# A change to a kernel

A Trainium2 kernel in Tile. Each change is traced through the code before it is run; then its result is given, and at the end why.

## The reference

~~~python
import numpy as np
import jax
import jax.numpy as jnp
def _softmax(x, axis=-1):
    return jax.nn.softmax(x, axis=axis)
def _gelu(x):
    return jax.nn.gelu(x, approximate=True)
def _silu(x):
    return jax.nn.silu(x)
def _sigmoid(x):
    return jax.nn.sigmoid(x)
def _layernorm(x, axis=-1, eps=1e-05):
    m = jnp.mean(x, axis=axis, keepdims=True)
    v = jnp.var(x, axis=axis, keepdims=True)
    return (x - m) / jnp.sqrt(v + eps)
def _scatter_add(tgt, idx, src, axis=0):
    return tgt.at[idx].add(src)
def _segment_sum(src, seg, n):
    return jax.ops.segment_sum(src, seg, n)
kernel_name = 'mk_seq_preln_d1_jaxref_r4_da95c1'
def setup_inputs(seed: int=0):
    np.random.seed(seed)
    _w = jnp.asarray
    def _L0_attn_setup():
        import jax, jax.numpy as jnp
        import numpy as np
        B, S, D = (4, 512, 256)
        key = jax.random.key(seed)
        k1, k2, k3, k4 = jax.random.split(key, 4)
        x = jax.random.normal(k1, (B, S, D), dtype=jnp.float32)
        Qw = jax.random.normal(k2, (D, D), dtype=jnp.float32) / 40
        Kw = jax.random.normal(k3, (D, D), dtype=jnp.float32) / 40
        Vw = jax.random.normal(k4, (D, D), dtype=jnp.float32) / 40
        return {'x': x, 'Qw': Qw, 'Kw': Kw, 'Vw': Vw}
    _L0_attn_in = _L0_attn_setup()
    def _L0_ffn_setup():
        import jax, jax.numpy as jnp
        import numpy as np
        D_IN, D_H, D_OUT = (256, 256, 256)
        D_MOE = 1024
        N_EXPERTS = 8
        TOP_K = 2
        key = jax.random.key(seed)
        ks = jax.random.split(key, 10)
        s = lambda d: 1.0 / np.sqrt(d)
        x = jax.random.normal(ks[0], (2, 512, D_IN), dtype=jnp.float32)
        W_in = jax.random.normal(ks[1], (D_IN, D_H), dtype=jnp.float32) * s(D_IN)
        b_in = jnp.zeros((D_H,), jnp.float32)
        W_gate = jax.random.normal(ks[2], (D_H, N_EXPERTS), dtype=jnp.float32) * s(D_H)
        b_gate = jnp.zeros((N_EXPERTS,), jnp.float32)
        W1 = jax.random.normal(ks[3], (N_EXPERTS, D_H, D_MOE), dtype=jnp.float32) * s(D_H)
        b1 = jnp.zeros((N_EXPERTS, D_MOE), jnp.float32)
        W2 = jax.random.normal(ks[4], (N_EXPERTS, D_MOE, D_H), dtype=jnp.float32) * s(D_MOE)
        b2 = jnp.zeros((N_EXPERTS, D_H), jnp.float32)
        W_out = jax.random.normal(ks[5], (D_H, D_OUT), dtype=jnp.float32) * s(D_H)
        b_out = jnp.zeros((D_OUT,), jnp.float32)
        return {'x': x, 'W_in': W_in, 'b_in': b_in, 'W_gate': W_gate, 'b_gate': b_gate, 'W1': W1, 'b1': b1, 'W2': W2, 'b2': b2, 'W_out': W_out, 'b_out': b_out}
    _L0_ffn_in = _L0_ffn_setup()
    _d = {'L0_attn_x': _L0_attn_in['x'], 'L0_attn_Qw': _L0_attn_in['Qw'], 'L0_attn_Kw': _L0_attn_in['Kw'], 'L0_attn_Vw': _L0_attn_in['Vw'], 'L0_ffn_W_in': _L0_ffn_in['W_in'], 'L0_ffn_b_in': _L0_ffn_in['b_in'], 'L0_ffn_W_gate': _L0_ffn_in['W_gate'], 'L0_ffn_b_gate': _L0_ffn_in['b_gate'], 'L0_ffn_W1': _L0_ffn_in['W1'], 'L0_ffn_b1': _L0_ffn_in['b1'], 'L0_ffn_W2': _L0_ffn_in['W2'], 'L0_ffn_b2': _L0_ffn_in['b2'], 'L0_ffn_W_out': _L0_ffn_in['W_out'], 'L0_ffn_b_out': _L0_ffn_in['b_out']}
    _x0 = _d['L0_attn_x']
    _d['L0_attn_x'] = jax.random.normal(jax.random.fold_in(jax.random.key(seed), 1), (1, 4096, 256), dtype=_x0.dtype)
    del _x0
    return _d
def reference(L0_attn_x, L0_attn_Qw, L0_attn_Kw, L0_attn_Vw, L0_ffn_W_in, L0_ffn_b_in, L0_ffn_W_gate, L0_ffn_b_gate, L0_ffn_W1, L0_ffn_b1, L0_ffn_W2, L0_ffn_b2, L0_ffn_W_out, L0_ffn_b_out):
    def _L0_attn_ref(x, Qw, Kw, Vw):
        import jax, jax.numpy as jnp
        import numpy as np
        B, S, D = (4, 512, 256)
        Q = x @ Qw
        K = x @ Kw
        V = x @ Vw
        d = x.shape[-1]
        S_len = x.shape[-2]
        mask = jnp.where(jnp.tril(jnp.ones((S_len, S_len), dtype=x.dtype)) == 0, -jnp.inf, 0.0).astype(x.dtype)
        scores = jnp.einsum('bqd,bkd->bqk', Q, K) / jnp.sqrt(jnp.asarray(d, x.dtype))
        scores = scores + mask
        attn = jax.nn.softmax(scores, axis=-1)
        return jnp.einsum('bqk,bkd->bqd', attn, V)
    def _L0_ffn_ref(x, W_in, b_in, W_gate, b_gate, W1, b1, W2, b2, W_out, b_out):
        import jax, jax.numpy as jnp
        import numpy as np
        D_IN, D_H, D_OUT = (256, 256, 256)
        D_MOE = 1024
        N_EXPERTS = 8
        TOP_K = 2
        B, S, _ = x.shape
        h = x @ W_in + b_in
        t = h.reshape(B * S, -1)
        logits = t @ W_gate + b_gate
        probs = jax.nn.softmax(logits, axis=-1)
        topv, topi = jax.lax.top_k(probs, TOP_K)
        topv = topv / jnp.sum(topv, axis=-1, keepdims=True)
        route = jnp.zeros_like(probs).at[jnp.arange(t.shape[0])[:, None], topi].set(topv)
        mid = jax.nn.relu(jnp.einsum('nd,edh->neh', t, W1) + b1)
        eout = jnp.einsum('neh,ehd->ned', mid, W2) + b2
        moe_out = jnp.einsum('ne,ned->nd', route, eout)
        out = moe_out.reshape(B, S, -1) @ W_out + b_out
        return out
    x = L0_attn_x
    x = x + _L0_attn_ref(_layernorm(x, axis=-1), L0_attn_Qw, L0_attn_Kw, L0_attn_Vw)
    x = x + _L0_ffn_ref(_layernorm(x, axis=-1), L0_ffn_W_in, L0_ffn_b_in, L0_ffn_W_gate, L0_ffn_b_gate, L0_ffn_W1, L0_ffn_b1, L0_ffn_W2, L0_ffn_b2, L0_ffn_W_out, L0_ffn_b_out)
    return x
_drawn_inputs = setup_inputs
def setup_inputs(seed=0):
    import zlib
    import numpy as np
    out = dict(_drawn_inputs(seed))
    spreads = {'L0_ffn_b_in': (0.0, 0.1),
     'L0_ffn_b_gate': (0.0, 0.1),
     'L0_ffn_b1': (0.0, 0.1),
     'L0_ffn_b2': (0.0, 0.1),
     'L0_ffn_b_out': (0.0, 0.1)}
    factors = {}
    for name, (base, spread) in spreads.items():
        noise = np.random.default_rng([zlib.crc32(name.encode()), seed]).standard_normal(out[name].shape)
        drawn = base * np.exp(spread * noise) if base else spread * noise
        out[name] = jnp.asarray(drawn.astype(out[name].dtype))
    for name, factor in factors.items():
        out[name] = (out[name] * factor).astype(out[name].dtype)
    return out
~~~

## The kernel

This version passes the check below. Parts that the changes do not touch are left out, as marked.

~~~python
from contextlib import ExitStack
from functools import partial
import concourse.bass as bass
import concourse.tile as tile
from concourse import mybir
from concourse.bass import ds, ts
from concourse.masks import make_identity, make_upper_triangular
from concourse._compat import with_exitstack
F32 = mybir.dt.float32
I32 = mybir.dt.int32
AF = mybir.ActivationFunctionType
ALU = mybir.AluOpType
AX = mybir.AxisListType
SP = mybir.EngineType.SP
P = 128
EPS = 1e-5
MASKED = -1e38
TB = 512
QB = 256
NS = 24
SB = 256
SH = 128
SQR = 64
TOPK = 2
LINE = 16
SQ = 32
LATE = 2
USUAL = 6
CALM = 4
TURNED = (4, 2)
KT = VT = 8
@with_exitstack
def preln_attention_moe_kernel(
# ... lines 34 to 37 left out
    Kw: bass.AP,
    Vw: bass.AP,
    W_in: bass.AP,
    b_in: bass.AP,
# ... lines 42 to 50 left out
):
    nc = tc.nc
    _, S, D = x.shape
    NE, _, FF = W1.shape
    NT = S // P
    NB = S // TB
    TPB = TB // P
    ND = D // P
    NF = FF // P
    QSCALE = 1.0 / D**0.5
    R = S + SB
    assert TOPK * LATE * TB // NE >= SB
    REST = TOPK * S - SB
    NBLK = (REST - NE * (SB - SQR)) // SB
    NHALF = (REST - NE * (SH - SQR)) // SH - NBLK * (SB // SH)
    NPAIR = ((REST - NE) // SQR + NE - (NBLK * SB + NHALF * SH) // SQR + 1) // 2
    NONE = TOPK * S
    NFULL = -((NE * (SB - 1) - TOPK * (S - LATE * TB)) // SB)
    SU = SB // P
    xs = x.rearrange("o (b t p) d -> (o b) p t d", t=TPB, p=P)
    outs = out.rearrange("o (n p) d -> (o n) p d", p=P)
    const = ctx.enter_context(tc.tile_pool(name="const", bufs=1))
    stream = ctx.enter_context(tc.tile_pool(name="stream", bufs=1))
    dram = ctx.enter_context(tc.tile_pool(name="dram", bufs=1, space=bass.MemoryType.DRAM))
    attn = ctx.enter_context(tc.tile_pool(name="attn", bufs=1))
    psum = ctx.enter_context(tc.tile_pool(name="psum", bufs=1, space=bass.MemoryType.PSUM))
    def ps_mm(name):
        return psum.tile([P, TB], F32, tag="mm", name=name, bufs=4)
    def ps_tr(name):
        return psum.tile([P, TB], F32, tag="tr", name=name, bufs=2)
    def ps_o(name):
        return psum.tile([P, TB], F32, tag="o", name=name, bufs=2)
    rows = dram.tile([TOPK * (S + P), D], F32, name="rows")
    slots = dram.tile([NE * R, LINE], I32, name="slots")
    bias1 = dram.tile([NE * P, NF], F32, name="bias1")
    parts = dram.tile([TOPK * S, D], F32, name="parts")
    zeros = const.tile([P, P], F32, tag="zeros", name="zeros")
    nc.vector.memset(zeros, 0.0)
    def warm(n, pw):
        for _ in range(n):
            done = nc.tensor.matmul(
                pw[:, :QB],
                lhsT=zeros,
                rhs=zeros.unsqueeze(1).to_broadcast([P, QB // P, P]),
                start=True,
                stop=True,
            )
            tc.keep_in_program_order(done)
    warm(5, ps_mm("warm"))
    xb = [stream.tile([P, TPB, D], F32, tag=f"x{b}", name=f"x{b}") for b in range(NB)]
    def load_square(w, name):
        t = const.tile([P, ND, w.shape[1]], F32, tag=name, name=name)
        nc.sync.dma_start(out=t, in_=w.rearrange("(c p) e -> p c e", p=P))
        return t
    def square(name):
        return attn.tile([P, ND, D], F32, tag="sq", name=name, bufs=4)
    def load_row(v, name):
        t = const.tile([P, v.shape[0]], F32, tag=name, name=name)
        nc.sync.dma_start(out=t, in_=v.partition_broadcast(P))
        return t
    kw_sb, qw_sb = square("kw"), square("qw")
    for t, w in ((kw_sb, Kw), (qw_sb, Qw)):
        nc.scalar.dma_start(out=t, in_=w.rearrange("(c p) e -> p c e", p=P))
    for j in range(TPB):
        nc.sync.dma_start(out=xb[0][:, j, :], in_=xs[0][:, j, :])
    vw_sb = load_square(Vw, "vw")
    nc.sync.dma_start(out=xb[1], in_=xs[1])
    DG = D + NE
    win_sb = const.tile([P, ND, DG], F32, tag="win", name="win")
    nc.sync.dma_start(out=win_sb[:, :, :D], in_=W_in.rearrange("(c p) e -> p c e", p=P))
    wgate_sb = load_square(W_gate, "wgate")
    NBR = NE * NF + ND
    brows = const.tile([NBR, P], F32, tag="brows", name="brows")
    nc.sync.dma_start(out=brows[: NE * NF, :], in_=b1.rearrange("e (f p) -> (e f) p", p=P))
    nc.sync.dma_start(out=brows[NE * NF :, :], in_=b_in.rearrange("(c p) -> c p", p=P))
    for b in range(2, NB):
        nc.sync.dma_start(out=xb[b], in_=xs[b])
    wout_sb = load_square(W_out, "wout")
    bgate_bc = load_row(b_gate, "bgate")
    bin_bc = load_row(b_in, "bin")
    bout_bc = load_row(b_out, "bout")
    ident = const.tile([P, P], F32, tag="ident", name="ident")
    make_identity(nc, ident)
    mask = const.tile([P, P], F32, tag="mask", name="mask")
    nc.gpsimd.memset(mask, 0.0)
    nc.gpsimd.affine_select(
        out=mask,
        in_=mask,
        compare_op=ALU.is_ge,
        fill=MASKED,
        base=0,
        pattern=[[1, P]],
        channel_multiplier=-1,
    )
    ones = const.tile([P, P], F32, tag="ones", name="ones")
    nc.gpsimd.memset(ones, 1.0)
    half = const.tile([P, NT], F32, tag="half", name="half")
    nc.gpsimd.memset(half, -0.5)
    def prepare_biases():
        ptb = ps_tr("pbias")
        nc.tensor.transpose(ptb[:, :NBR], brows, ident[:NBR, :NBR])
        biasT = const.tile([P, NBR], F32, tag="biasT", name="biasT")
        nc.scalar.copy(biasT, ptb[:, :NBR])
        nc.sync.dma_start(
            out=bias1.rearrange("(e p) f -> p e f", p=P),
            in_=biasT[:, : NE * NF].rearrange("p (e f) -> p e f", f=NF),
        )
        winT = piece("winT", ND, D)
        for k in range(ND):
            pt = ps_tr(f"pwin{k}")
            for c in range(ND):
                nc.tensor.transpose(pt[:, ts(c, P)], win_sb[:, c, ts(k, P)], ident)
            nc.scalar.copy(winT[:, k, :], pt[:, :D])
        for c in range(ND):
            pg = ps_o(f"pwg{c}")
            for k in range(ND):
                nc.tensor.matmul(
                    pg[:, :NE],
                    lhsT=winT[:, k, ts(c, P)],
                    rhs=wgate_sb[:, k, :],
                    start=(k == 0),
                    stop=(k == ND - 1),
                )
            nc.vector.tensor_copy(win_sb[:, c, D:], pg[:, :NE])
        binc = piece("binc", ND, P)
        nc.vector.tensor_copy(
            binc, biasT[:, NE * NF :].unsqueeze(2).to_broadcast([P, ND, P])
        )
        pg = ps_o("pbg")
        for k in range(ND):
            nc.tensor.matmul(
                pg[:, :NE],
                lhsT=binc[:, k, :],
                rhs=wgate_sb[:, k, :],
                start=(k == 0),
                stop=(k == ND - 1),
            )
        nc.vector.tensor_tensor(bgate_bc, pg[:, :NE], bgate_bc, ALU.add)
    stats = ctx.enter_context(tc.tile_pool(name="stats", bufs=4))
    lns = [
        tuple(
            const.tile([P, NT, w], F32, tag=f"ln{k}{s}", name=f"ln{k}{s}")
            for s, w in (("mv", 2), ("rstd", 1), ("shift", 1))
        )
        for k in range(2)
    ]
    def ln_stats(k, t):
        st = stats.tile([P, 6], F32, tag="bn", name=f"bn{k}_{t}")
        nc.vector.bn_stats(out=st, in_=xb[t // TPB][:, t % TPB, :])
        nc.vector.bn_aggr(out=lns[k][0][:, t, :], in_=st)
    def ln_rstd(k, b, tiles=TPB):
        s = ts(b, tiles)
        mv, rstd, _ = lns[k]
        nc.gpsimd.tensor_scalar_add(rstd[:, s, 0], mv[:, s, 1], EPS)
        nc.gpsimd.tensor_tensor(rstd[:, s, 0], rstd[:, s, 0], half[:, s], ALU.pow)
    def ln_rows(k, b, fill=None, tiles=TPB):
        mv, rstd, shift = lns[k]
        z = attn.tile([P, TPB, D], F32, tag=f"z{k}", name=f"z{k}_{b}", bufs=1)
        def shifts(n):
            s = ts(n, tiles)
            return nc.vector.scalar_tensor_tensor(
                shift[:, s, :], mv[:, s, 0:1], -1.0, rstd[:, s, :], ALU.mult, ALU.mult
            )
        def normalize(j):
            t = b * TPB + j
            return nc.vector.tensor_scalar(
                z[:, j, :], xb[b][:, j, :], rstd[:, t, :], shift[:, t, :], ALU.mult, ALU.add
            )
        todo = []
        for j in range(TPB):
            if j % tiles == 0:
                todo.append(partial(shifts, (b * TPB + j) // tiles))
            todo.append(partial(normalize, j))
        if fill is None:
            for do in todo:
                do()
        else:
            fill += todo
        return z
    def turn(k, b, z, zT, first=False):
        pts = [ps_mm(f"pz{k}_{b}_{c}") for c in range(ND)]
        some = [(c, j) for c in range(ND) for j in range(TPB)]
        for c, j in sorted(some, key=lambda cj: cj[1]) if first else some:
            done = nc.tensor.transpose(pts[c][:, ts(j, P)], z[:, j, ts(c, P)], ident)
            if first:
                tc.keep_in_program_order(done)
        for c in range(ND):
            if first and c:
                nc.scalar.copy(zT[:, c, :], pts[c])
            else:
                nc.vector.tensor_copy(zT[:, c, :], pts[c])
    def squares_todo(to, of):
        return [
            partial(nc.vector.transpose, to[ts(f, SQ)][..., ts(q, SQ)], of[ts(q, SQ)][..., ts(f, SQ)])
            for f in range(P // SQ)
            for q in range(P // SQ)
        ]
    def rows_todo(hT, h):
        return squares_todo(
            hT.rearrange("p c (u s) -> p c u s", s=P), h.rearrange("p u (c f) -> p c u f", f=P)
        )
    share = [const.tile([P, NT], F32, tag=f"share{k}", name=f"share{k}") for k in range(TOPK)]
    seen = const.tile([P, NE], F32, tag="seen0", name="seen0")
    nc.gpsimd.memset(seen, 0.0)
    def enter(b, zT, pool, behind=False):
        hr = pool.tile([P, TPB, D], F32, tag="hr", name=f"hr{b}", bufs=1)
        lg = pool.tile([P, TPB, NE], F32, tag="lg", name=f"lg{b}", bufs=2)
        for j in range(TPB):
            ph = ps_mm(f"ph{b}_{j}")
            for c in range(ND):
                done = nc.tensor.matmul(
                    ph[:, :DG],
                    lhsT=zT[:, c, ts(j, P)],
                    rhs=win_sb[:, c, :],
                    start=(c == 0),
                    stop=(c == ND - 1),
                )
                if behind:
                    tc.keep_in_program_order(done)
                    behind = False
            nc.vector.tensor_tensor(lg[:, j, :], ph[:, D:DG], bgate_bc, ALU.add)
            nc.vector.tensor_tensor(hr[:, j, :], ph[:, :D], bin_bc, ALU.add)
        for k in range(TOPK):
            put = nc.sync.dma_start(
                out=rows[ts(b, TOPK * TB), :].rearrange("(t p k) d -> p t k d", p=P, k=TOPK)[
                    :, :, k, :
                ],
                in_=hr,
            )
            if b == NB - 1:
                tc.add_to_no_dep_group("last", put.ins)
        return lg
    def route(b, lg, seen, pool, behind=False):
        def small(name, w=1):
            return pool.tile([P, TPB, w], F32, tag=name, name=f"{name}{b}", bufs=2)
        def wide(a):
            return a.to_broadcast([P, TPB, NE])
# ... lines 288 to 309 left out
        now = const.tile([P, NE], F32, tag=f"seen{b + 1}", name=f"seen{b + 1}")
        nc.vector.tensor_tensor(now, past[:, TPB - 1, :], both[:, TPB - 1, :], ALU.add)
        pk = ps_tr(f"pk{b}") if behind else ps_o(f"pk{b}")
        pkv = pk[:, : TPB * NE]
        done = nc.tensor.matmul(
            pkv, lhsT=before, rhs=both.rearrange("p t e -> p (t e)"), start=True, stop=False
        )
        if behind:
            tc.keep_in_program_order(done)
        nc.tensor.matmul(
            pkv, lhsT=ones, rhs=past.rearrange("p t e -> p (t e)"), start=False, stop=True
        )
        place = small("place", NE)
# ... lines 323 to 325 left out
        for k in range(TOPK):
            nc.vector.tensor_tensor(hot[k], hot[k], place, ALU.mult)
            at, ati = small(f"at{k}"), pool.tile(
# ... lines 329 to 332 left out
            for j in range(TPB):
                put = nc.gpsimd.indirect_dma_start(
                    out=slots,
                    out_offset=bass.IndirectOffsetOnAxis(ap=ati[:, j : j + 1], axis=0),
# ... lines 337 to 340 left out
                tc.add_to_no_dep_group("slots", put.ins)
                if b == NB - 1:
                    tc.add_to_no_dep_group("last", put.ins)
        tot = small("tot")
        nc.vector.tensor_tensor(tot, top[0], top[1], ALU.add)
        nc.vector.reciprocal(tot, tot)
        for k in range(TOPK):
            nc.vector.tensor_tensor(
                share[k][:, ts(b, TPB)], top[k][:, :, 0], tot[:, :, 0], ALU.mult
            )
        return now
    def piece(name, *shape):
        return attn.tile([P, *shape], F32, tag="s", name=name, bufs=NS)
    zT = [attn.tile([P, ND, TB], F32, tag="kt", name=f"zT{b}", bufs=KT) for b in range(NB)]
    vb = [attn.tile([P, TPB, D + 1], F32, tag="v", name=f"v{b}", bufs=VT) for b in range(NB)]
    qk_sb = attn.tile([P, ND, D], F32, tag="qk", name="qk")
    qT = {}
    def prepare_scores(between):
        wT = {}
        for name, w in (("qwT", qw_sb), ("kwT", kw_sb)):
            wT[name] = square(name)
            pt = ps_tr(f"p{name}")
            for h in range(ND):
                for c in range(ND):
                    nc.tensor.transpose(pt[:, ts(h * ND + c, P)], w[:, c, ts(h, P)], ident)
            nc.scalar.copy(wT[name].rearrange("p h d -> p (h d)"), pt)
        for c in range(ND):
            pp = ps_mm(f"pqk{c}")
            for h in range(ND):
                if c and not h:
                    between()
                done = nc.tensor.matmul(
                    pp[:, :D],
                    lhsT=wT["qwT"][:, h, ts(c, P)],
                    rhs=wT["kwT"][:, h, :],
                    start=(h == 0),
                    stop=(h == ND - 1),
                )
                tc.keep_in_program_order(done)
            nc.vector.tensor_scalar_mul(qk_sb[:, c, :], pp[:, :D], QSCALE)
    def stats0(b, tiles=TPB):
        for t in range(b * TPB, (b + 1) * TPB):
            ln_stats(0, t)
            if (t + 1) % tiles == 0:
                ln_rstd(0, t // tiles, tiles)
    def project(b):
        qT[b] = attn.tile([P, ND, TB], F32, tag="qT", name=f"qT{b}", bufs=2)
        for o in range(ND):
            pp = ps_mm(f"pq{b}_{o}")
            for c in range(ND):
                nc.tensor.matmul(
                    pp,
                    lhsT=qk_sb[:, c, ts(o, P)],
                    rhs=zT[b][:, c, :],
                    start=(c == 0),
                    stop=(c == ND - 1),
                )
            done = nc.vector.tensor_copy(qT[b][:, o, :], pp)
        return done
    def values(b):
        nc.gpsimd.memset(vb[b][:, :, D : D + 1], 1.0)
        for j in range(TPB):
            pv = ps_o(f"pv{b}_{j}")
            for c in range(ND):
                nc.tensor.matmul(
                    pv[:, :D],
                    lhsT=zT[b][:, c, ts(j, P)],
                    rhs=vw_sb[:, c, :],
                    start=(c == 0),
                    stop=(c == ND - 1),
                )
            nc.scalar.copy(vb[b][:, j, :D], pv[:, :D])
    KU = QB // P
    QPB = TB // QB
    def scores(g, fill=()):
# ... lines 416 to 418 left out
        top = attn.tile([P, QB], F32, tag="top", name=f"top{g}", bufs=2)
        for c in range(g + 1):
            ps = ps_mm(f"ps{g}_{c}")
            s = piece(f"s{g}_{c}", KU, QB)
            ss.append(s)
            for u in range(KU):
                kt = c * KU + u
                lo = u * P if c == g else 0
                for d in range(ND):
                    nc.tensor.matmul(
                        ps[:, u * QB + lo : (u + 1) * QB],
                        lhsT=zT[kt // TPB][:, d, ts(kt % TPB, P)],
                        rhs=qT[b][:, d, q * QB + lo : (q + 1) * QB],
                        start=(d == 0),
# ... lines 433 to 435 left out
            if c < g:
                nc.scalar.copy(flat, ps)
                if c == 0:
                    mx = flat
                else:
                    old = mx
                    mx = attn.tile([P, TB], F32, tag="mx", name=f"mx{g}_{c}", bufs=2)
                    done = nc.vector.tensor_tensor(mx, ps, old, ALU.max)
                    for do in fill[len(fill) * (c - 1) // parts_of : len(fill) * c // parts_of]:
                        tc.keep_in_program_order(done)
                        done = do()
                    if fill:
                        tc.keep_in_program_order(done)
                continue
            for u in range(KU):
# ... lines 451 to 454 left out
                if u + 1 < KU:
                    nc.scalar.copy(s[:, u, (u + 1) * P :], ps[:, u * QB + (u + 1) * P : (u + 1) * QB])
            if mx is None:
                nc.vector.tensor_copy(top, s[:, 0, :])
            else:
                nc.vector.tensor_tensor(top, mx[:, :QB], mx[:, QB:], ALU.max)
                nc.vector.tensor_tensor(top, top, s[:, 0, :], ALU.max)
# ... lines 462 to 465 left out
        def finish(behind=False):
            pt = ps_tr(f"pt{g}")
            for u in range(KU):
                done = nc.tensor.transpose(pt[:, ts(u, P)], top[:, ts(u, P)], ident)
                if behind:
                    tc.keep_in_program_order(done)
                    behind = False
            m = attn.tile([P, KU], F32, tag="m", name=f"m{g}", bufs=2)
            nc.vector.tensor_reduce(
                m, pt[:, :QB].rearrange("p (u k) -> p u k", k=P), AX.X, ALU.max
            )
            pm = ps_tr(f"pmax{g}")
            for u in range(KU):
                nc.tensor.transpose(pm[:, ts(u, P)], m[:, u : u + 1].to_broadcast([P, P]), ident)
            for c in range(g + 1):
                s = ss[c]
# ... lines 482 to 493 left out
    def attend(g, ss, between):
        home = ps_mm if g == NT // KU - 1 else ps_o
        po = [home(f"po{g}_{u}") for u in range(KU)]
        for c in range(g + 1):
# ... lines 498 to 509 left out
        for u in range(KU):
            t = g * KU + u
            rinv = attn.tile([P, 1], F32, tag="rinv", name=f"rinv{t}", bufs=4)
# ... lines 513 to 518 left out
    def plan(k, seen, n, size, spare, taken=None):
        def row8(name, dt=F32):
            return const.tile([P, NE], dt, tag=name + k, name=name + k)
        def table(name, *w, dt=F32):
            return const.tile([P, n, *w], dt, tag=name + k, name=name + k)
        def over_blocks(a):
            return a.unsqueeze(1).to_broadcast([P, n, NE])
# ... lines 526 to 564 left out
        total = const.tile([P, 1], I32, tag="total" + k, name="total" + k)
        nc.vector.tensor_copy(total, upto[:, NE - 1 :])
        return whose_i, base_i, now, total
    def plan_late(seen, early):
        def row8(name):
            return const.tile([P, NE], F32, tag=name + "z", name=name + "z")
        def one(name, dt=F32):
            return const.tile([P, 1], dt, tag=name + "z", name=name + "z")
        counts = const.tile([P, 2, NE], F32, tag="countz", name="countz")
# ... lines 574 to 602 left out
    def take_late():
        at = nc.values_load(
            tables["z"][1][:1, :1],
            engines=[SP],
            min_val=0,
            max_val=NE * R - SB,
            skip_runtime_bounds_check_because=sure,
        )
        where = slots[ds(at, SB), :1].rearrange("(p u) o -> p (u o)", u=SU)
        nc.sync.dma_start(out=late_slot, in_=where)
        put = nc.sync.dma_start(out=where, in_=none)
        tc.add_to_no_dep_group("last", put.ins)
    sure = "whose and base are clamped when they are computed"
    AHEAD = 3
    ALONE = AHEAD + 4
# ... lines 618 to 629 left out
    HOMES = (KT + VT) // 4
    def sets_of(item):
        return 2 if item[0] == "d" else 1
    def fetch_rows(item):
# ... lines 634 to 638 left out
        slot = const.tile([P, su], I32, tag="slot", name=f"slot_{name}", bufs=10)
# ... lines 640 to 673 left out
    def fetch_weights(item, homes=None):
# ... lines 675 to 691 left out
        for j, (e, (home, bufs)) in enumerate(zip(es, homes)):
            w1 = [
                attn.tile([P, FF], F32, tag=home, name=f"w1_{k}{m}_{j}_{c}", bufs=bufs)
                for c in range(ND)
            ]
            for c in range(ND):
                nc.sync.dma_start(
                    out=w1[c], in_=W1[ds(e, 1), ts(c, P), :].rearrange("o p f -> p (o f)")
                )
            c1 = const.tile([P, NF], F32, tag="c1", name=f"c1_{k}{m}_{j}", bufs=7)
            nc.sync.dma_start(out=c1, in_=bias1[ds(e * P, P), :])
            sets.append((w1, [], c1))
        for j, (e, (home, bufs)) in enumerate(zip(es, homes)):
            for c in range(2):
                w2 = attn.tile(
                    [P, NF // 2, D], F32, tag=home, name=f"w2_{k}{m}_{j}_{c}", bufs=bufs
                )
                nc.sync.dma_start(
                    out=w2,
                    in_=W2[ds(e, 1), ts(c, FF // 2), :].rearrange("o (f p) d -> p (o f) d", p=P),
                )
                sets[j][1].append(w2)
            rest = P // parties
            nc.sync.dma_start(
                out=c2[ts(j, rest), :], in_=b2[ds(e, 1), :].to_broadcast([rest, D])
            )
        return sets, c2
    steady = False
    def pin(done):
        if steady:
            tc.keep_in_program_order(done)
    def squares(to, of):
        for do in squares_todo(to, of):
            pin(do())
    def turn_rows(item, h):
        k, m = item
        su = h.shape[1]
        hT = piece(f"hT_{k}{m}", ND, su * P)
        for do in rows_todo(hT, h):
            pin(do())
        return hT
    def hidden(item, got, hT, behind=()):
# ... lines 734 to 741 left out
        for f in range(NF):
            if f % 2 == 0:
                mid.append(piece(f"mid_{k}{m}_{f}", 2, SB))
            pm = ps_mm(f"pm_{k}{m}_{f}")
            for c in range(ND):
                pin(
                    nc.tensor.matmul(
                        pm[:, :SB],
                        lhsT=w1[c][:, ts(f, P)],
# ... lines 751 to 765 left out
    def hidden_half(name, sets, hT):
        rest = P // len(sets)
        raw = attn.tile([P, FF], F32, tag="z1T", name=f"raw_{name}", bufs=1)
        for i in range(FF // TB):
            pm = ps_mm(f"pm_{name}_{i}")
            for c in range(ND):
                for j, (w1, _, _) in enumerate(sets):
                    pin(
                        nc.tensor.matmul(
                            pm[ts(j, rest), :],
                            lhsT=hT[:, c, ts(j, rest)],
# ... lines 777 to 780 left out
                    )
            pin(nc.scalar.copy(raw[:, ts(i, TB)], pm))
        mid = attn.tile([P, NF, P], F32, tag="qT", name=f"mid_{name}", bufs=2)
        squares(mid, raw.rearrange("p (b f) -> p b f", f=P))
# ... lines 785 to 790 left out
        def finish(f):
            on = mid[:, f, :rest]
            pin(nc.scalar.activation(on, on, AF.Relu, bias=sets[0][2][:, f : f + 1]))
        return [mid[:, f, :] for f in range(NF)], [partial(finish, f) for f in range(NF)]
    def contribute(item, got, mid):
        k, m = item
# ... lines 797 to 799 left out
        y = attn.tile([P, su, D], F32, tag="mx" if su > 1 else "y", name=f"y_{k}{m}", bufs=2)
        for u in range(su):
            name = f"pe_{k}{m}_{u}"
            pe = ps_o(name) if u else ps_tr(name)
            for f in range(NF):
                for j, (_, w2, _) in enumerate(sets):
                    pin(
                        nc.tensor.matmul(
                            pe[ts(j, rest), :D],
                            lhsT=mid[f][:, ts(u, P)][:, ts(j, rest)],
# ... lines 810 to 814 left out
            pin(nc.vector.tensor_tensor(y[:, u, :], pe[:, :D], c2, ALU.add))
            put = nc.gpsimd.indirect_dma_start(
                out=parts,
                out_offset=bass.IndirectOffsetOnAxis(ap=slot[:, u : u + 1], axis=0),
                in_=y[:, u, :],
                in_offset=None,
                bounds_check=NONE - 1,
                oob_is_err=False,
            )
            tc.declare_no_dep(put.ins, group="parts", reason="assignments are distinct")
            tc.add_to_no_dep_group("parts", put.ins)
            if k == "z":
                tc.declare_no_dep(put.ins, group="out", reason="late tokens are others")
    stats0(0, 1)
    first_rows = ln_rows(0, 0, tiles=1)
    def turn_first():
        warm(4, ps_o("warm2"))
        turn(0, 0, first_rows, zT[0], True)
    prepare_scores(turn_first)
    ready = project(0)
    with tc.issue_after(ready.ins):
        stats0(1)
    before = const.tile([P, P], F32, tag="before", name="before")
    make_upper_triangular(nc, before, 1.0, diag=False)
    rank = const.tile([P, TPB, NE], F32, tag="rank", name="rank")
    first = const.tile([P, TPB, NE], F32, tag="first", name="first")
    number = const.tile([P, NE], F32, tag="number", name="number")
    for e in range(NE):
        nc.gpsimd.memset(rank[:, :, e : e + 1], float(NE - e))
        nc.gpsimd.memset(first[:, :, e : e + 1], float(e * R))
        nc.gpsimd.memset(number[:, e : e + 1], float(e))
    none = const.tile([P, SU], I32, tag="none", name="none")
    nc.gpsimd.memset(none, NONE)
    late_slot = const.tile([P, SU], I32, tag="late_slot", name="late_slot")
    blocks = const.tile([P, NFULL], F32, tag="blocks", name="blocks")
    nc.gpsimd.iota(
        blocks, [[1, NFULL]], base=0, channel_multiplier=0, allow_small_or_imprecise_dtypes=True
    )
    assign = const.tile([P, NT * TOPK + LINE], I32, tag="assign", name="assign")
    nc.gpsimd.memset(assign[:, NT * TOPK :], NONE)
    nc.gpsimd.iota(
        assign[:, : NT * TOPK].rearrange("p (t k) -> p t k", k=TOPK),
        [[TOPK * P, NT], [1, TOPK]],
# ... lines 858 to 860 left out
    empty = attn.tile([P, SB], I32, tag="s", name="empty", bufs=NS)
    nc.gpsimd.memset(empty, NONE)
    nc.sync.dma_start(
        out=slots.rearrange("(p n r) o -> p n (r o)", p=P, r=SB // LINE),
        in_=empty.unsqueeze(1).to_broadcast([P, NE * R // P * LINE // SB, SB]),
    )
    zero = piece("zero", D)
    nc.gpsimd.memset(zero, 0.0)
    nc.sync.dma_start(
        out=rows[TOPK * (S - LATE * TB) :, :].rearrange("(t p) d -> p t d", p=P),
        in_=zero.unsqueeze(1).to_broadcast([P, TOPK * (LATE * TPB + 1), D]),
# ... lines 872 to 875 left out
    prepare_biases()
    ahead = ln_rows(0, 1)
    fill, lg, got, hTs = [], None, {}, {}
    for g in range(NT // KU):
        b, q = divmod(g, QPB)
        between = {}
        nxt = None
        if g + 1 < NT // KU:
            nxt, finish = scores(g + 1, fill)
            if g < CALM:
                finish()
            else:
                between[min(g - 2, 4)] = [partial(finish, True)]
        fill = []
        if q == 0 and b == NB - 1:
            early = seen
            tables["a"] = plan("a", early, NFULL, SB, 0)
            for n in range(AHEAD + 1):
                got[n] = fetch_rows(work[n])
        if q == 0 and b > 0:
            def send(behind=False):
                nonlocal lg
                lg = enter(b - 1, z1T, attn, behind)
            if b - 1 < TURNED[1]:
                turn(1, b - 1, rows1, z1T)
                send()
            else:
                between[5] = [partial(send, True)]
        if q == 0 and b == NB - 1:
            def fetch_first():
                for n in range(AHEAD):
                    got[n] += fetch_weights(work[n])
            def find():
                nonlocal seen
                seen = route(b - 1, lg, seen, attn, True)
            between[6], between[11] = [fetch_first], [find]
            weighed = AHEAD
        elif q == 0 and b + 1 < TURNED[0]:
            turn(0, b + 1, ahead, zT[b + 1])
        attend(g, row, between)
        row = nxt
        if q == 0 and b + 1 < NB:
            project(b + 1)
            values(b + 1)
            if b > 0:
                seen = route(b - 1, lg, seen, attn)
        if q == 0 and b + 2 < NB:
            stats0(b + 2)
            by_dve = b + 2 >= TURNED[0]
            ahead = ln_rows(0, b + 2, fill if by_dve else None)
            if by_dve:
                fill += rows_todo(zT[b + 2], ahead)
        if q == QPB - 1:
            ln_rstd(1, b)
            z1T = attn.tile([P, ND, TB], F32, tag="z1T", name=f"z1T{b}", bufs=1)
            by_dve = TURNED[1] <= b < NB - 1
            rows1 = ln_rows(1, b, fill if by_dve else None)
            if by_dve:
                fill += rows_todo(z1T, rows1)
    HT = TPB // 2
    yps, accs = {}, {}
    def collect(b):
        for i in range(2):
            home, bufs = (("kt", KT), ("v", VT))[i]
            yp = attn.tile([P, HT, TOPK, D], F32, tag=home, name=f"yp{b}_{i}", bufs=bufs)
            part = parts[ds((b * TPB + i * HT) * P * TOPK, HT * P * TOPK), :].rearrange(
                "(t p k) d -> p t k d", p=P, k=TOPK
            )
            step = 1 if b == 0 else HT
            for j in range(0, HT, step):
                get = nc.sync.dma_start(out=yp[:, j : j + step], in_=part[:, j : j + step])
                if b < NB - LATE:
                    tc.add_to_no_dep_group("out", get.ins)
            yps[b, i] = yp
    def add_up(b):
        for i in range(2):
            acc = accs[b, i] = piece(f"acc{b}_{i}", HT, D)
            for j in range(HT):
                t = b * TPB + i * HT + j
# ... lines 955 to 962 left out
                        ALU.add,
                    )
                )
    def gather(b):
        pts = [ps_tr(f"pa{b}_{c}") for c in range(ND)]
        if b > 0:
            add_up(b)
        for i in range(2):
            for j in range(HT):
                for c in range(ND):
                    nc.tensor.transpose(
                        pts[c][:, ts(i * HT + j, P)], accs[b, i][:, j, ts(c, P)], ident
                    )
        aT = [piece(f"aT{b}_{c}", TB) for c in range(ND)]
        for c in range(ND):
            nc.scalar.copy(aT[c], pts[c])
        return aT
    def leave(b, aT):
        for i in range(2):
            ot = piece(f"ot{b}_{i}", HT, D)
            for j in range(HT):
                pf = ps_mm(f"pf{b}_{i}_{j}")
                for c in range(ND):
                    nc.tensor.matmul(
                        pf[:, :D],
                        lhsT=aT[c][:, ts(i * HT + j, P)],
                        rhs=wout_sb[:, c, :],
                        start=(c == 0),
                        stop=(c == ND - 1),
                    )
                t = i * HT + j
                nc.vector.tensor_tensor(ot[:, j, :], pf[:, :D], xb[b][:, t, :], ALU.add)
                if b == NB - 1:
                    nc.sync.dma_start(out=outs[b * TPB + t], in_=ot[:, j, :])
            if b < NB - 1:
                t = b * TPB + i * HT
                nc.sync.dma_start(out=outs[t : t + HT].rearrange("t p d -> p t d"), in_=ot)
    for n in range(AHEAD):
        hTs[n] = turn_rows(work[n], got[n][1])
    mid, behind = hidden(work[0], got[0], hTs.pop(0))
    for n, item in enumerate(work):
# ... lines 1004 to 1012 left out
        if n + AHEAD + 1 < len(work):
            got[n + AHEAD + 1] = fetch_rows(work[n + AHEAD + 1])
        while weighed < len(work) and sum(map(sets_of, work[n : weighed + 1])) <= HOMES:
            got[weighed] += fetch_weights(
                work[weighed], [("v", VT)] if work[weighed][0] == "z" else None
            )
            weighed += 1
        if AHEAD < n <= AHEAD + NB:
            xr = xb[n - AHEAD - 1]
            nc.gpsimd.tensor_tensor(
                xr, xr, bout_bc.unsqueeze(1).to_broadcast([P, TPB, D]), ALU.add
            )
# ... lines 1025 to 1027 left out
        if n == 0:
            turn(1, NB - 1, rows1, z1T)
            lg = enter(NB - 1, z1T, attn)
        if n == 1:
            seen = route(NB - 1, lg, seen, attn)
            tables["z"], seen = plan_late(seen, early)
            tables["b"] = plan("b", seen, NBLK - NFULL, SB, SQR - 1, tables["a"][2])
            def twice(k):
                taken = const.tile([P, NE], F32, tag="twice" + k, name="twice" + k)
                nc.vector.tensor_scalar_mul(taken, tables[k][2], 2.0)
                return taken
            tables["c"] = plan("c", seen, NHALF, SH, SQR - 1, twice("b"))
            tables["d"] = plan("d", seen, 2 * NPAIR, SQR, SQR - 1, twice("c"))
        if n == len(work) - 1:
            for b in range(NB - LATE):
                collect(b)
            add_up(0)
# ... lines 1045 to 1057 left out
    steady = False
    for b in range(NB - LATE, NB):
        collect(b)
    aT = gather(0)
    for b in range(NB):
        following = gather(b + 1) if b + 1 < NB else None
        leave(b, aT)
        aT = following
_INS = [
    "L0_attn_x", "L0_attn_Qw", "L0_attn_Kw", "L0_attn_Vw",
# ... lines 1068 to 1070 left out
_OUTS = [((1, 4096, 256), "float32")]
def kernel(**inputs):
# ... lines 1073 to 1079 left out
    for name in _INS:
        a = _np.ascontiguousarray(inputs[name])
        arrays[f"in_{name}_dram"] = a
        args.append(nc.dram_tensor(f"in_{name}_dram", a.shape, _mybir.dt.from_np(a.dtype), kind="ExternalInput").ap())
    for i, (shape, dtype) in enumerate(_OUTS):
        dt = _mybir.dt.from_np(_np.dtype(dtype))
        args.append(nc.dram_tensor(f"out_{i}_dram", shape, dt, kind="ExternalOutput").ap())
# ... lines 1087 to 1092 left out
~~~

## The check

Each version is built for the chip and then run in the instruction-level simulator with its race detector on. The run must end, and the outputs must be finite and agree with the reference within bounds. A version can fail by a data race, a semaphore race, a deadlock, NaN or inf, wrong values, a read of memory that it has not written, or a refusal by the build. The simulator fills memory that was never written with NaN and refuses most reads of bytes that still belong to an earlier tile. Tile gives a tile its slot at its first write; tiles of one tag take their slots in the order in which the code first writes them, while other ready work may be reordered; a deadlock over slots is found when the kernel is built. The race detector takes semaphore waits and drains, with what follows from them, as order. Queue order serves between TensorE's matmuls and transposes, except in the row-tile case below; on another engine it does not order a compute instruction's write after an earlier compute instruction's read, whatever the distance. It also counts as data races, when nothing orders them, two engines on one PSUM bank and 32-partition quadrant, reads included; two matmuls from different row tiles of one tiling mode into one bank and quadrant; and two Pool instructions in which different Q7 cores both read or both write the same 16 partitions, the cores being counted from each operand's start partition. A wait on an engine's compute instruction covers its earlier compute instructions. Most reads of SBUF or PSUM bytes last written under another tensor's name are refused, padding included.

## Change 1, to the kernel above

~~~diff
--- before.py
+++ after.py
@@ -201,8 +201,14 @@
     def ln_rstd(k, b, tiles=TPB):
         s = ts(b, tiles)
         mv, rstd, _ = lns[k]
-        nc.gpsimd.tensor_scalar_add(rstd[:, s, 0], mv[:, s, 1], EPS)
-        nc.gpsimd.tensor_tensor(rstd[:, s, 0], rstd[:, s, 0], half[:, s], ALU.pow)
+        todo = (
+            partial(nc.gpsimd.tensor_scalar_add, rstd[:, s, 0], mv[:, s, 1], EPS),
+            partial(nc.gpsimd.tensor_tensor, rstd[:, s, 0], rstd[:, s, 0], half[:, s], ALU.pow),
+        )
+        for do in todo:
+            done = do()
+            if tiles < TPB:
+                tc.keep_in_program_order(done)
     def ln_rows(k, b, fill=None, tiles=TPB):
         mv, rstd, shift = lns[k]
         z = attn.tile([P, TPB, D], F32, tag=f"z{k}", name=f"z{k}_{b}", bufs=1)
@@ -827,10 +833,7 @@
                 tc.declare_no_dep(put.ins, group="out", reason="late tokens are others")
     stats0(0, 1)
     first_rows = ln_rows(0, 0, tiles=1)
-    def turn_first():
-        warm(4, ps_o("warm2"))
-        turn(0, 0, first_rows, zT[0], True)
-    prepare_scores(turn_first)
+    prepare_scores(lambda: turn(0, 0, first_rows, zT[0], True))
     ready = project(0)
     with tc.issue_after(ready.ins):
         stats0(1)
@@ -898,7 +901,7 @@
                 lg = enter(b - 1, z1T, attn, behind)
             if b - 1 < TURNED[1]:
                 turn(1, b - 1, rows1, z1T)
-                send()
+                between[b] = [partial(send, True)]
             else:
                 between[5] = [partial(send, True)]
         if q == 0 and b == NB - 1:
@@ -908,7 +911,7 @@
             def find():
                 nonlocal seen
                 seen = route(b - 1, lg, seen, attn, True)
-            between[6], between[11] = [fetch_first], [find]
+            between[6], between[13] = [fetch_first], [find]
             weighed = AHEAD
         elif q == 0 and b + 1 < TURNED[0]:
             turn(0, b + 1, ahead, zT[b + 1])
@@ -975,7 +978,7 @@
                     )
         aT = [piece(f"aT{b}_{c}", TB) for c in range(ND)]
         for c in range(ND):
-            nc.scalar.copy(aT[c], pts[c])
+            (nc.vector.tensor_copy if b == 0 and c else nc.scalar.copy)(aT[c], pts[c])
         return aT
     def leave(b, aT):
         for i in range(2):
~~~

### Trace

1. The hunks in order.
 - H1, `ln_rstd`: the same two Pool instructions over `rstd[:, s, 0]`, `mv` and `half`, now built as partials. `tc.keep_in_program_order` applies when `tiles < TPB`.
 - H2, start-up: `warm(4, ps_o("warm2"))` goes, with its one "o" bank. `turn(0, 0, first_rows, zT[0], True)` stays as the `between` callback of `prepare_scores`.
 - H3, main loop: `send()` right after `turn(1, ...)` becomes `between[b] = [partial(send, True)]`. It touches the dict `between`, the "mm" PSUM tag, "hr", "lg", `z1T` and the DRAM tile `rows`.
 - H4: `find` moves from key 11 to key 13 of `between`; it calls `route`, with tag "tr" for `pk`.
 - H5, `gather`: for `b == 0` and c = 1, the copy of `pts[1]` into `aT[1]` moves from Scalar to Vector.

2. H1. Calls with tiles below 4 come only from `stats0(0, 1)`, which runs t = 0..3 with `ln_rstd(0, t, 1)`. That gives eight Pool instructions, each pair on one column of `rstd`. `ln_rstd(1, b)` and `stats0(1)` onward use tiles = 4 and stay unpinned. Does the pin demand something that comes later in the code? The inputs are `mv[:, t, 1]`, written by `bn_aggr` just before, and `half`, set by `nc.gpsimd.memset(half, -0.5)` earlier. Code order and data order agree. The operands are the same SBUF ones. The second Pool instruction reads partitions that the same core wrote, and Tile still tracks the dependency. Nothing is lost here.

3. H2. Who reads the bank of `warm2`? Nobody: it was a throwaway product of `zeros`. The next "o" tile takes the slot by its own first write with `start=True`. `turn` with `first` writes `pts[c][:, ts(j, P)]` in full for j = 0..3 and then copies both. In "mm", `warm` takes one slot, then `pqk0`, `pz0_0_0`, `pz0_0_1` and `pqk1` follow: the callback sits before the matmul of c = 1, h = 0, so the pz tiles are written first. With four slots, `pqk1` reuses the slot of `warm`, whose matmuls are done. Only warm-up time is affected.

4. H3, the first trip that meets it. The branch needs `q == 0 and b > 0` and `b - 1 < TURNED[1]`, and TURNED[1] is 2. So b is 1 or 2, which is g = 2 or g = 4. At g = 2, `scores(3, fill)` returns `nxt, finish`. Since 2 < CALM = 4, `finish()` runs at once and `between` is still empty. Then `turn(1, 0, rows1, z1T)` runs and `between[1] = [partial(send, True)]`. `attend(2, row, between)` has c = 0, 1, 2, so key 1 lies inside its range. The lines of `attend` that use `between` are left out. The old keys 2 to 4, 5, 6 and 11 show that they are positions in the c loop.

5. Is `lg` set before it is used on that trip? `route(b - 1, lg, seen, attn)` is called after `attend(g, row, between)`. `send` declares `nonlocal lg`, and b is still 1 when it runs. `z1T` is replaced only at `q == QPB - 1`, one trip later. So g = 2 is sound. `turn(0, b + 1, ahead, zT[b + 1])` now comes before `send`. Its tiles are in "mm" and are evacuated by Vector, with no dependency on `send`.

6. The second trip, g = 4. `divmod(4, 2)` gives b = 2, q = 0. `scores(5, fill)` returns `nxt, finish`. Here `g < CALM` is 4 < 4, which is false, so `between[min(g - 2, 4)] = [partial(finish, True)]` writes key min(2, 4) = 2. Then `b - 1` is 1 < 2, so `turn(1, 1, rows1, z1T)` runs and `between[b] = [partial(send, True)]` writes key 2 as well. Is it an append? No: it is a plain assignment, and the list holding `finish` is replaced. `finish` is a local name that the next trip rebinds at g = 5. So the `finish` of block 5 is never called.

7. A later trip for contrast: at g = 6, b = 3, `finish` goes to key min(4, 4) = 4 and `send` to key 5 by the else branch. Those keys are distinct. At g = 14, `finish` is at 4, `send` at 5, `fetch_first` at 6 and `find` at 13. `attend(14)` has c up to 14, so 13 is reached, and `route` at b = 7 runs after the `send` that sets `lg`. H4 holds as far as the printed lines show. The only collision is at g = 4.

8. What does the missing `finish` do? It transposes `top`, reduces to `m`, broadcasts the maximum through `pm`, and loops `for c in range(g + 1): s = ss[c]`. The body of that loop is left out. No printed line of `scores` outside it takes an exponential, and the loop is the only printed use of `pm`, so the softmax exponent over `ss` has to be there. At g = 5, `attend(5, row, ...)` therefore multiplies `vb` by raw scores. The pieces were written by `nc.scalar.copy(flat, ps)` and by the diagonal lines. No read of a freed tile is visible, and `top` simply goes unread. No instruction waits on the missing ones, so no hang follows.

9. Finite or not? `mask` is 0 where query i >= key p and `MASKED = -1e38` elsewhere. The diagonal lines 451 to 454 are left out, but the mask belongs there, because `top` takes the maximum from `s` afterwards. Without the exponent, query 0 of a diagonal tile keeps 127 entries near -1e38. The last column of `vb` is 1.0, so the row sum is about -1.27e40, past the fp32 limit of 3.4e38: it becomes -inf, as for every query with four or more masked keys. The numerators sum -1e38 times values of spread sqrt(256)/40 = 0.4. Over 127 keys that is about 4.5e38, so many columns overflow too. `rinv` of -inf is -0, and inf times 0 is NaN. That enters `xb[2]`, then the second layer norm of tokens 1280 to 1535, the router and the output.

10. H5. `nc.vector.tensor_copy(aT[1], pts[1])` reads fp32 PSUM and writes SBUF, which is legal for Vector. `pts[0]` and `pts[1]` are two "tr" tiles and so two banks. The Trainium skill (PSUM) makes collisions a matter of bank and quadrant, and Scalar on one bank beside Vector on the other is clean. The matmuls of `leave` read `aT[1]` through a tracked dependency. No fault.

11. Weighing. One fault is certain on every schedule: at g = 4 the key 2 entry is overwritten, so block 5 is never exponentiated. The values are then wrong for sure, and the -1e38 mask entries drive the row sums to -inf and the products to NaN before any comparison. Plain finite wrong values are the lesser alternative, should the unseen diagonal lines treat the mask otherwise. The forecast is NaN or inf.

Verdict before the run: it produces NaN or inf (chance of passing: 2 in 100).

### Result

The version produced NaN or inf.

~~~text
NonfiniteError: po5_0_1248 has 124 nonfinite elements, 96.875%
~~~

## Trying a fix

Step 6 found this fault: `send` overwrites `finish` at key 2. In `po5_0_1248`, block 5, u = 0, step 9's sums overflow for queries 0 to 123, each with four or more masked keys: the message's 124 elements, 96.875% of 128.

~~~diff
--- before.py
+++ after.py
@@ -902,5 +902,5 @@
             if b - 1 < TURNED[1]:
                 turn(1, b - 1, rows1, z1T)
-                between[b] = [partial(send, True)]
+                between[2 * b - 1] = [partial(send, True)]
             else:
                 between[5] = [partial(send, True)]
~~~

At g = 2 the key is 1, as before; at g = 4 it is 3, behind `finish` at 2 and inside `attend(4)`'s range 0 to 4. Both callbacks then run, one key apart as at g = 6, and `lg` is set before `route`. The patch adds no tile. What remains is a fault hidden so far in the new pins, in `send` at the early trips, or in `find` at key 13; the left-out lines of `attend` leave that small risk. Chance of passing: 90 in 100.

The patched version passed the check.

The passing run bears out distinct keys as the cure: `finish` and `send` both stay registered at g = 4. It was not run on a chip. Nothing of the change is given up; only the second trip's `send` sits one key later, at 3. No printed line shows another colliding key. That the 128 elements are row sums, and that `attend` calls what each key holds, rests on left-out lines. No hunk was tested alone.

## Why change 1 failed

The deciding rule is in the code: assigning to a dict key replaces its list, and a callback that is no longer in `between` is never called. In the first kernel `send()` was called directly after `turn(1, ...)`, so key 2 held `finish` alone at g = 4. A chip would be harmed too, since the exponent instructions are missing from the program itself.

The trace in hindsight. The forecast was right. Step 6 decided it, and step 9's "four or more masked keys" gives the count in the message. Step 8 placed the exponent in the left-out body of `finish`, and step 9 placed the mask in the left-out diagonal lines; the result supports both, and settles step 11's doubt about finite wrong values. Step 8 is inexact on one point: it calls the loop the only printed use of `pm`, but the loop's body is left out, and the only printed use is the transpose that writes `pm`. The failing run stopped at `po5_0`, so it did not reach the NaN in `xb[2]` and the router, nor the attention trips after block 5, key 13 and the Vector copy in `gather`. The patched version ran through those later parts and passed, which agrees with steps 7 and 10.

To carry over. When a change stores a callback in a dict that other code also fills, compute every key for each trip, above all the trip where a threshold such as `g < CALM` switches, and check that no assignment drops a callback that still has to run. Where two callbacks would share a key, the second can be added to the list there, either can be given a key of its own, or one can be called directly, as the first kernel calls `send()`.
